# A change to a kernel

A Trainium2 kernel in raw Bass. Each change is traced through the code before it is run; then its result is given, and at the end why.

## The inputs

From the reference program:

~~~python
kernel_name = 'mk_lm_tower_d1_tok_ids768_r4_ca64c2'
~~~

The reference program's inputs, by name, type and shape:

~~~text
x: int32 [8, 256]
L0_tok_embedding: float32 [8000, 192]
L0_tok_pos_enc: float32 [256, 192]
L0_tok_ln_g: float32 [4, 192]
L0_tok_ln_b: float32 [4, 192]
L0_tok_Win: float32 [4, 384, 192]
L0_tok_b_in: float32 [4, 384]
L0_tok_convw: float32 [4, 192, 4]
L0_tok_convb: float32 [4, 192]
L0_tok_Wd: float32 [4, 192, 192]
L0_tok_bd: float32 [4, 192]
L0_tok_WB: float32 [4, 192, 192]
L0_tok_bB: float32 [4, 192]
L0_tok_WC: float32 [4, 192, 192]
L0_tok_bC: float32 [4, 192]
L0_tok_Wout: float32 [4, 192, 192]
L0_tok_bout: float32 [4, 192]
L0_attn_Wq: float32 [192, 64]
L0_attn_Wk: float32 [192, 64]
L0_attn_Wv: float32 [192, 192]
L0_attn_Wf: float32 [192, 64]
L0_attn_bf: float32 [64]
L0_attn_Wo: float32 [192, 192]
L0_attn_gamma: float32 [192]
L0_attn_beta: float32 [192]
L0_ffn_gamma_in: float32 [192]
L0_ffn_slots1: float32 [8, 16, 192]
L0_ffn_gamma2: float32 [8, 192]
L0_ffn_w_slot2: float32 [8, 192, 768]
L0_ffn_w1: float32 [8, 4, 192, 1024]
L0_ffn_b1: float32 [8, 4, 1024]
L0_ffn_w2: float32 [8, 4, 512, 192]
L0_ffn_b2: float32 [8, 4, 192]
~~~

## The kernel

This version passes the check below. Parts that the changes do not touch are left out, as marked.

~~~python
import concourse.bass as bass
from concourse import mybir
from contextlib import ExitStack
F32 = mybir.dt.float32
F32R = mybir.dt.float32r
I32 = mybir.dt.int32
ALU = mybir.AluOpType
ACT = mybir.ActivationFunctionType
AX = mybir.AxisListType
P = 128
B, S, D, LAYERS, KC, V = 8, 256, 192, 4, 4, 8000
T = B * S
# ... lines 13 to 19 left out
TPC = CH // P
# ... lines 21 to 27 left out
E1N, S1N, E2N, MN = 8, 16, 4, 4
NS = E1N * S1N
KE = E1N * E2N
# ... lines 31 to 39 left out
def blocks(nc, A, out, keep):
    with ExitStack() as ctx:
# ... lines 42 to 50 left out
        X = sb("X", [P, NT, D])
# ... lines 52 to 60 left out
        ident = sb("ident", [P, P])
# ... lines 62 to 78 left out
        keep.update(X=X, st=st, ident=ident, g2=g2, gin=gin, iavg=iavg, mhalf=mhalf, rz1=rz1, xn=xn,
# ... lines 80 to 143 left out
        MM, TP, OP = keep["MM"], keep["TP"], keep["OP"]
        s = {}
        for n in """ld_tok ld_p ld_c gat0 gat1 gat2 gat3 dw_u  dw_z dw_o dw_b init_x bou ident_ok pads pe_u pe_v
                 pe_z pe_bz pe_b pe_c pe_t pe_o pe_y    ac_u ac_tap ac_sig ac_sghi
                 ac_hhi ac_uchi ac_dec ac_xn ac_y ac_wu  ac_wz ac_wo lo_wu lo_wz lo_wo  dv_st dv_mv pl_rs pl_nb dv_conv dv_uclo dv_hlo dv_sglo dv_x dv_inp dv_scan dv_hc dv_idx ld_aw
                 ac_aw dv_aw pl_ac pl_cl pe_f pe_av pe_at pe_num pe_t2 pe_ao ac_f ac_eq ac_vs ac_xn2 ac_h2
# ... lines 150 to 168 left out
        def _(sp):
# ... lines 170 to 189 left out
        def add_beta(dv, l):
            ub = pc[:, l, 0, UB:UB + 3]
            return dv.tensor_tensor(ub, TP[0][:, 0:3], ub, ALU.add)
# ... lines 193 to 204 left out
        def _(pl):
            pl.memset(ident[:], 0.0).then_inc(s["ident_ok"], 1)
            pl.wait_ge(s["ident_ok"], 1)
            pl.affine_select(out=ident[:], in_=ident[:], compare_op=ALU.not_equal, fill=1.0, base=0,
# ... lines 209 to 356 left out
        def act_hi(ac, j):
            for h in range(H2):
# ... lines 359 to 361 left out
                ac.copy(hhi[0:PH[h], j % 2, h, :], TP[h][0:PH[h], :]).then_inc(s["ac_hhi"], 1)
# ... lines 363 to 396 left out
        def act_att(ac):
            ac.wait_ge(s["pl_ac"], 11)
            def values(a):
                if a >= 2:
                    ac.wait_ge(s["pe_num"], 2 * (a - 1))
                for t in range(2):
                    ac.wait_ge(s["pe_av"], 2 * a + t + 1)
                    ac.copy(vs[:, a % 2, 2 * t:2 * t + 2, 0:D], OP[t][:, 0:2 * D].rearrange("p (t d) -> p t d", t=2)
                            ).then_inc(s["ac_vs"], 1)
            for a in range(NC + 1):
# ... lines 407 to 413 left out
                else:
# ... lines 415 to 418 left out
                    for t in range(TPC):
                        ac.activation(xn2[:, t, :], OP[t // 2][:, (t % 2) * (D + 2):(t % 2) * (D + 2) + D], ACT.Identity,
                                      bias=nb2[:, t:t + 1], scale=s2[:, t:t + 1]).then_inc(s["ac_xn2"], 1)
                    if a == 3:
                        first["high"](ac, 0)
                    for h in range(H2):
# ... lines 425 to 428 left out
                        ac.activation(h2f[r, h, :], TP[h][r, :], ACT.Identity, bias=agb[r, h, 1:2],
# ... lines 430 to 443 left out
        def _(ac):
# ... lines 445 to 533 left out
        def dve_hlo(dv, j):
            for h in range(H2):
# ... lines 536 to 538 left out
                dv.tensor_tensor(hhi[P - DB:P, j % 2, 1, :] if h else hlo[:, j % 2, :], TP[h][0:PH[h], :],
# ... lines 540 to 579 left out
        def dve_att(dv):
            def norm(a):
                if a:
                    dv.wait_ge(s["dv_nb2"], a)
                for b in range(2):
                    dv.wait_ge(s["pe_num"], 2 * a + b + 1)
                    ds = OP[b][:, 0:2 * (D + 2)].rearrange("p (t w) -> p t w", t=2)[:, :, D]
                    start(dv.tensor_scalar(den[:, 2 * b:2 * b + 2], ds, 1e-6, None, ALU.add))
                    for t in range(2):
                        start(dv.bn_stats(st2[:, 2 * b + t, :], OP[b][:, t * (D + 2):t * (D + 2) + D]))
# ... lines 590 to 606 left out
                if a:
                    dv.wait_ge(s["ac_xn2"], TPC * a)
# ... lines 609 to 651 left out
        def _(dv):
# ... lines 653 to 696 left out
            for i in range(STEPS + 2):
# ... lines 698 to 721 left out
                if 2 <= i:
# ... lines 723 to 726 left out
                    for t in range(TPC):
                        dv.wait_ge(s["pe_o"], 2 * k + t // 2 + 1)
                        xx = X[:, TPC * kc + t, :]
                        dv.scalar_tensor_tensor(out=xx, in0=OP[t // 2][:, (t % 2) * D:(t % 2 + 1) * D], scalar=y[:, t:t + 1],
# ... lines 731 to 793 left out
        def pe_tr(pe, j):
# ... lines 795 to 797 left out
            for h in range(H2):
                for t in range(TPC):
                    r = pe.transpose(TP[h][0:PH[h], t * P:(t + 1) * P], xn[:, j % 2, t, h * P:h * P + PH[h]], ident[:])
                r.then_inc(s["pe_t"], 1)
        def pe_beta(pe, l, n):
            for h in range(H2):
                r = pe.matmul(TP[0][:, n:n + 1], wst["u"][0:PH[h], h, (UA, UV, VA)[n]], pc[0:PH[h], l, h, B_:B_ + 1],
# ... lines 805 to 807 left out
        def _(pe):
# ... lines 809 to 817 left out
            for i in range(STEPS + 2):
# ... lines 819 to 828 left out
                    five(pe, MM[1][:], *wu, UV, *x).then_inc(s["pe_u"], 1)
                if c == 3 and l + 1 < LAYERS:
                    pe.wait_ge(s["dv_phi"], 5 + l)
                if i <= STEPS:
                    pe_tr(pe, i + 1)
                if i < STEPS:
                    if i >= 2:
                        pe.wait_ge(s["dv_hc"], 2 * (i - 2) + 1)
                    five(pe, MM[2][:], *wu, VA, *x).then_inc(s["pe_v"], 1)
                if i == 0:
                    pe.wait_ge(s["dv_phi"], 2)
                    for h in range(H2):
                        r = pe.transpose(MM[3][:, h * NS:(h + 1) * NS], slots1[:, h * P:(h + 1) * P], ident[:])
                    r.then_inc(s["pe_ph"], 1)
                if i == STEPS + 1:
                    pe_keys(pe, 0)
                    pe_tr(pe, STEPS + 2)
                if 2 <= i:
                    k = i - 2
                    def sums(tiles):
                        for t in tiles:
                            for h in range(H2):
                                r = pe.matmul(MM[3][:, t:t + 1], hc[0:PH[h], k % 2, h, t * P:(t + 1) * P], ones[0:PH[h], 0:1],
                                              start=(h == 0), stop=(h == 1))
                        return r
                    pe.wait_ge(s["dv_hc"], 2 * (k + 1))
                    sums((0, 1))
                    pe.wait_ge(s["dv_sglo"], 2 * (k + 1))
                    pe.wait_ge(s["lo_wo"], k // NC + 1)
                    for t in range(TPC):
                        if k >= 1 and t % 2 == 0:
                            pe.wait_ge(s["dv_x"], TPC * (k - 1) + t + 2)
                        r = five(pe, OP[t // 2][:, (t % 2) * D:(t % 2 + 1) * D], whi["o"][k // NC % 2], wlo["o"][k // NC % 2], slice(0, D),
                                 sghi[:, k % 3], sglo[:, k % 3], slice(t * P, (t + 1) * P), rows=True)
                        if t % 2:
                            r.then_inc(s["pe_o"], 1)
                    sums((2, 3)).then_inc(s["pe_y"], 1)
                if i == STEPS + 1:
                    pe_keys(pe, 1)
                if 1 <= i <= STEPS:
                    k = i - 1
                    pe.wait_ge(s["dv_uclo"], 2 * (k + 1))
                    pe.wait_ge(s["lo_wz"], k // NC + 1)
                    x = (uchi[:, k % 2], uclo[:, k % 2], ALL)
                    z = whi["z"][k // NC % 2], wlo["z"][k // NC % 2]
                    if i == 1:
                        pe.wait_ge(s["dv_phi"], 4)
                    if i < STEPS:
                        pe.wait_ge(s["ac_u"], 2 * i + 1)
                    five(pe, MM[0][:], *z, BZ, *x).then_inc(s["pe_bz"], 1)
                    if k >= 1:
                        pe.wait_ge(s["ac_y"], k)
                    beta = c == 2 and l + 1 < LAYERS
                    if beta:
                        pe.wait_ge(s["dw_u"], 16 * (l + 2))
                        pe.wait_ge(s["dv_hlo"], 2 * (i + 2))
                        pe_beta(pe, l + 1, 0)
                    five(pe, MM[3][:], *z, ZA, *x).then_inc(s["pe_z"], 1)
                    if beta:
                        pe_beta(pe, l + 1, 1)
                    if i < STEPS:
                        pe.wait_ge(s["ac_sig"], 2 * i + 1)
                    five(pe, MM[1][:], *z, BA, *x).then_inc(s["pe_b"], 1)
                    if beta:
                        pe_beta(pe, l + 1, 2).then_inc(s["pe_ph"], 1)
                    if i < STEPS:
                        pe.wait_ge(s["ac_sig"], 2 * i + 2)
                    five(pe, MM[2][:], *z, CA, *x).then_inc(s["pe_c"], 1)
                    pe.wait_ge(s["ac_dec"], 2 * k + 2)
                    five(pe, MM[3][0:DB, :], *z, CB, *x).then_inc(s["pe_c"], 1)
            def values(a):
                j = STEPS + a
                if a == 0:
                    pe.wait_ge(s["dv_x"], TPC * STEPS)
                elif a == 1:
                    pe.wait_ge(s["ac_vs"], 2)
                else:
                    pe.wait_ge(s["ac_xn2"], TPC * (a - 1))
                for t in range(TPC):
                    r = five(pe, OP[t // 2][:, (t % 2) * D:(t % 2 + 1) * D], awhi, awlo, slice(2 * P, 2 * P + D),
# ... lines 909 to 915 stand in the diff
                pe.wait_ge(s["dv_as"], 2 * (a + 1))
                for t in range(TPC):
                    r = five(pe, MM[2 * (a % 2) + t // 2][:, (t % 2) * D:(t % 2 + 1) * D], awhi, awlo,
                             slice(2 * P + D, 2 * P + 2 * D), h2hi, h2lo, slice(t * P, (t + 1) * P), rows=True)
                    if t % 2:
                        r.then_inc(s["pe_ao"], 1)
            def match(a):
                m = 2 * (a % 2)
                if a >= 2:
                    pe.wait_ge(s["dv_xa"], 2 * (a - 1))
                pe.wait_ge(s["dv_qp"], a + 1)
                pe.wait_ge(s["dv_kp"], a + 1)
                for b in range(BPC):
                    q = lambda l0, l1: qp[:, a % 2, b * S + l0:b * S + l1]
                    k = lambda l0, l1: kp[:, a % 2, b * S + l0:b * S + l1]
                    pe.matmul(MM[m + b][:, 0:P], k(0, P), q(0, P), start=True, stop=True)
# ... lines 932 to 943 stand in the diff
                    r.then_inc(s["pe_t2"], 1)
            def mix(a):
                pe.wait_ge(s["ac_vs"], 2 * min(a + 2, NC))
                if a:
                    pe.wait_ge(s["ac_xn2"], TPC * a)
                for b in range(BPC):
                    pe.wait_ge(s["dv_as"], 2 * a + b + 1)
                    v = lambda t: vs[:, a % 2, 2 * b + t, 0:D + 1]
                    pe.matmul(OP[b][:, 0:D + 1], ast[:, b, 0, :], v(0), start=True, stop=True)
                    pe.matmul(OP[b][:, D + 2:2 * D + 3], ast[:, b, 2, :], v(0), start=True, stop=False)
                    pe.matmul(OP[b][:, D + 2:2 * D + 3], ast[:, b, 1, :], v(1), start=False, stop=True).then_inc(s["pe_num"], 1)
            for a in range(NC + 1):
                if a < NC:
                    match(a)
                if a == 0:
                    values(0)
                    values(1)
                    pe_tr(pe, STEPS + 3)
                if a == 3:
                    first["turn"](pe, 0)
                    mix(3)
                if a >= 1:
                    turn_out(a - 1)
                if 1 <= a and a + 1 < NC:
                    values(a + 1)
                if a < 3:
                    mix(a)
                if a + 2 < NC:
                    pe_keys(pe, a + 2)
                if a == NC:
                    first["by_slot"](pe, 0)
                    first["by_token"](pe, 0)
                if a >= 1:
                    out_proj(a - 1)
        run_mixture(block)
def mixture(nc, A, out, keep, ts):
    X, ident, g2, gin, iavg, mhalf, rz1 = (keep[k] for k in ("X", "ident", "g2", "gin", "iavg", "mhalf", "rz1"))
    xn, hhi, hlo, phihi, philo = (keep[k] for k in ("xn", "hhi", "hlo", "phihi", "philo"))
    mvx, lnx = keep["mvx"], keep["lnx"]
    MM, TP, OP = keep["MM"], keep["TP"], keep["OP"]
    with ExitStack():
        at = [keep["overlay"]]
        s = {"st_out": keep["st_out"]}
        for n in """ld_ws0 ld_ws1 ld_b1 ld_u0 ld_u1 ld_u2 ld_u3 ld_d0 ld_d1 ld_d2 ld_d3 st_o0 st_o1
                 f_nb f_xn f_xg f_tr f_hhi f_hlo f_lt f_l f_mx f_mxt f_e f_d f_etr f_dtr f_e1t f_dt f_z
                 f_sl sq_ok v2_ok pow_ok f_yn f_yt f_yte f_me g_se g_s g_n g_tr g_ev
                 h_l2 h_l2m h_tr h_mxc h_mxd h_c h_d h_cn h_dn h_dtr h_d2 h_sl h_sle h_w h_wt
                 x_up x_gl x_act x_down x_o y_o y_x""".split():
            s[n] = nc.alloc_semaphore(n)
        def sb(name, shape, dt=F32):
            size = 4
            for n in shape[1:]:
                size *= n
            t = nc.alloc_sbuf_tensor_at(name, shape, dt, offset=at[0])
            at[0] += (size + 31) // 32 * 32
            return t
        YN = sb("YN", [P, NG, D])
        ynT = sb("ynT", [DH, NG, H2, NS])
        meT_at = at[0]
        meT = sb("meT", [DH, H2, E1N, NG, MN])
        E1T = sb("E1T", [NS, T])
        first_at = at[0]
        xg = sb("xg", [P, 2, TPC, D])
        D1 = sb("D1", [P, CH])
        E1 = sb("E1", [P, TPC, NS])
        DT = sb("DT", [P, TPC, 2, NS])
        sq = sb("sq", [P, D])
        sm1 = sb("sm1", [P, 2, 10, 8])
        assert at[0] <= keep["attention_at"]
        at[0] = first_at
        sl2T = sb("sl2T", [P, H2, KE, MN, NG])
        se2T_at = at[0]
        se2T = sb("se2T", [DH, H2, NG, E1N, E2N, MN])
        work = at[0]
        wsl = sb("wsl", [DH, 2, H2, E2N * D])
        assert at[0] <= 229368
        se2n = sb("se2n", [P, 2, E2N, D])
        sq2 = sb("sq2", [P, D])
        sm2 = sb("sm2", [P, 2, 3, E2N])
        assert at[0] <= 229368
# ... lines 1024 to 1052 left out
        SL = (OP[0], OP[1], MM[3], MM[2])
        YT = (TP[0], TP[1], OP[0], OP[1])
        YO = (*MM, *TP, *OP)
# ... lines 1056 to 1090 left out
        def high(ac, a):
            for h in range(H2):
# ... lines 1093 to 1097 left out
                ac.copy(hhi[0:PH[h], a % 2, h, :], TP[h][0:PH[h], :]).then_inc(s["f_hhi"], 1)
# ... lines 1099 to 1112 left out
        def low(dv, a):
            for h in range(H2):
# ... lines 1115 to 1119 left out
                dv.tensor_tensor(hhi[P - DB:P, a % 2, 1, :] if h else hlo[:, a % 2, :], TP[h][0:PH[h], :],
# ... lines 1121 to 1135 left out
        def turn(pe, a):
            for t in range(TPC):
# ... lines 1138 to 1142 left out
                for h in range(H2):
                    r = pe.transpose(TP[h][0:PH[h], t * P:(t + 1) * P], xg[:, a % 2, t, h * P:h * P + PH[h]], ident[:])
# ... lines 1145 to 1171 left out
        def run(block):
            @block.sync
            def _(sp):
                sp.wait_ge(ts["dv_xa"], 2 * NC)
                for e in range(E1N):
# ... lines 1177 to 1180 left out
                sp.wait_ge(s["g_se"], E1N)
                sp.wait_ge(s["g_tr"], 2 * E1N)
# ... lines 1183 to 1205 left out
            def _(pl):
# ... lines 1207 to 1213 left out
                for e in range(E1N):
# ... lines 1215 to 1218 left out
                pl.wait_ge(s["g_tr"], 2 * E1N)
                pl.memset(blk[:], 0.0).then_inc(ts["pl_f"], 1)
                bv = blk[:].rearrange("p (e n) -> p e n", e=E1N)
                pl.wait_ge(ts["pl_f"], 7)
                pl.affine_select(out=bv, in_=bv, compare_op=ALU.is_ge, fill=BIG, base=0,
                                 pattern=[[-S1N, E1N], [0, S1N]], channel_multiplier=1).then_inc(ts["pl_f"], 1)
                pl.wait_ge(ts["pl_f"], 8)
                pl.affine_select(out=bv, in_=bv, compare_op=ALU.is_ge, fill=BIG, base=S1N - 1,
                                 pattern=[[S1N, E1N], [0, S1N]], channel_multiplier=-1).then_inc(ts["pl_f"], 1)
# ... lines 1228 to 1232 left out
            def _(ac):
# ... lines 1234 to 1261 left out
                for e in range(E1N + 1):
                    if e < E1N:
# ... lines 1264 to 1274 left out
                    if e:
                        ac.wait_ge(s["g_tr"], 2 * e - 1)
                        ac.copy(se2T[:, 0, :, e - 1].rearrange("p g q m -> p q g m"),
                                TP[0][0:DH, :].rearrange("p (q g m) -> p q g m", q=E2N, g=NG)).then_inc(s["g_ev"], 1)
# ... lines 1279 to 1297 left out
                for q in range(NQ):
# ... lines 1299 to 1309 left out
                    ac.copy(sl2T[:, 0, :, :, GQ * q:GQ * (q + 1)],
                            OP[0][:].rearrange("p (g k m) -> p k m g", g=GQ, k=KE)).then_inc(s["h_sle"], 1)
# ... lines 1312 to 1324 left out
            def _(dv):
                shift(dv, 3)
                bc = lambda ap, n: ap.unsqueeze(2).broadcast_to([P, ap.shape[1], n])
                for a in range(NC):
# ... lines 1329 to 1362 left out
                    for g in range(8):
                        dv.wait_ge(s["f_yte"], 8 * a + g + 1)
                        dv.tensor_copy(meT[:, :, :, 8 * a + g, :],
                                       YT[g % 4][0:DH, 0:2 * (P + 32)].rearrange("p (h n) -> p h n", h=2)[:, :, P:].rearrange(
                                           "p h (e m) -> p h e m", e=E1N)).then_inc(s["f_me"], 1)
                def copy_query(e):
                    dv.wait_ge(s["g_tr"], 2 * e + 2)
                    dv.tensor_copy(se2T[:, 1, :, e].rearrange("p g q m -> p q g m"),
                                   TP[1][0:DH, :].rearrange("p (q g m) -> p q g m", q=E2N, g=NG)).then_inc(s["g_s"], 1)
                for e in range(E1N):
                    p, m = e % 2, 2 * (e % 2)
                    dv.wait_ge(s["sq_ok"], 8 * NC + E2N * (e + 1))
                    dv.tensor_scalar(sm2[:, p, 0], sm2[:, p, 2], EL2, None, ALU.add).then_inc(s["v2_ok"], 1)
                    if e:
                        copy_query(e - 1)
                    dv.wait_ge(s["pow_ok"], 2 * NC + e + 1)
                    for q in range(E2N):
                        dv.tensor_scalar(se2n[:, p, q, :], MM[m + q // 2][:, (q % 2) * D:(q % 2 + 1) * D],
                                         sm2[:, p, 1, q:q + 1], RD, ALU.mult, ALU.mult).then_inc(s["g_n"], 1)
                copy_query(E1N - 1)
                dv.wait_ge(ts["pl_f"], 9)
                def logits2(q):
                    dv.wait_ge(s["h_l2"], q + 1)
                    if q >= 2:
                        dv.wait_ge(s["h_c"], GQ * (q - 1))
                        dv.wait_ge(s["h_tr"], q - 1)
                    m4 = MM[0][:].rearrange("p (g n) -> p g n", g=GQ)
                    dv.tensor_tensor(L2[:, q % 2], m4, blk[:].unsqueeze(1).broadcast_to([P, GQ, NS]), ALU.add).then_inc(s["h_l2m"], 1)
                    dv.wait_ge(s["h_l2m"], q + 1)
                    if q:
                        dv.wait_ge(s["h_c"], GQ * q)
                    link(dv.tensor_reduce(sm3[:, 0, :], L2[:, q % 2], AX.X, ALU.max))
                    dv.tensor_scalar(sm3[:, 1, :], sm3[:, 0, :], -1.0, None, ALU.mult).then_inc(s["h_mxc"], 1)
                    dv.wait_ge(s["h_tr"], q + 1)
                    if q:
                        dv.wait_ge(s["h_d"], GQ * q)
                    link(dv.tensor_reduce(sm3[:, 4, :], MM[1][:].rearrange("p (g n) -> p g n", g=GQ), AX.X, ALU.max))
                    dv.tensor_scalar(sm3[:, 5, :], sm3[:, 4, :], -1.0, None, ALU.mult).then_inc(s["h_mxd"], 1)
                logits2(0)
                for q in range(NQ):
                    dv.wait_ge(s["h_c"], GQ * (q + 1))
                    link(dv.reciprocal(sm3[:, 3, :], sm3[:, 2, :]))
                    e1 = E1T[:, q * GQ * GT:(q + 1) * GQ * GT].rearrange("p (g t) -> p g t", g=GQ)
                    dv.tensor_tensor(e1, e1, bc(sm3[:, 3, :], GT), ALU.mult).then_inc(s["h_cn"], 1)
                    dv.wait_ge(s["h_d"], GQ * (q + 1))
                    link(dv.reciprocal(sm3[:, 7, :], sm3[:, 6, :]))
                    if q:
                        dv.wait_ge(s["h_dtr"], q)
                    dv.tensor_tensor(D2n[:], D2T[:], bc(sm3[:, 7, :], NS), ALU.mult).then_inc(s["h_dn"], 1)
                    if q + 1 < NQ:
                        logits2(q + 1)
                    dv.wait_ge(s["h_sl"], q + 1)
                    for half in range(2):
                        r = dv.tensor_copy(sl2T[half * DB:(half + 1) * DB, 1, :, :, GQ * q:GQ * (q + 1)],
                                           OP[1][0:DB].rearrange("p (g k m) -> p k m g", g=GQ, k=KE))
                        if half:
                            r.then_inc(s["h_sle"], 1)
                dv.wait_ge(s["ld_b1"], 16)
                def bias2(k, n, edge):
                    dv.wait_ge(s["x_down"], k + 1)
                    dv.wait_ge(s[f"ld_d{n}"], (k + (NW - n)) * (32 // NW))
                    if edge >= 0 or n >= 2:
                        dv.wait_ge(s[f"st_o{n % 2}"], (k - n % 2) * 8)
                    dv.tensor_tensor(osb[:, n % 2, :], OP[n % 2][:, 0:D], b2b[n][:], ALU.add).then_inc(s["x_o"], 1)
                def act(k, n, edge):
                    dv.wait_ge(s["x_up"], k + 1)
                    if edge >= 0 or n >= 2:
                        dv.wait_ge(s["x_down"], k - 1)
                    for c in range(HID // P):
                        dv.wait_ge(s["x_gl"], k * (HID // P) + (c + 1))
                        dv.scalar_tensor_tensor(out=ac2[:, n % 2, c, :], in0=MM[2 * (n % 2)][:, c * P:(c + 1) * P],
                                                scalar=b1b[:, k, c:c + 1],
                                                in1=gl[:, n % 2, c, :], op0=ALU.add, op1=ALU.mult).then_inc(s["x_act"], 1)
                    if edge >= 0 or n >= 1:
                        bias2(k - 1, (n - 1) % NW, -1 if edge < 0 else 0)
                experts(dv, act)
                bias2(KE - 1, NW - 1, 0)
                for t in range(NT):
                    dv.wait_ge(s["y_o"], t // 2 + 1)
                    dv.scalar_tensor_tensor(out=X[:, t, :], in0=YO[t // 2][:, (t % 2) * D:(t % 2 + 1) * D], scalar=rz1[:, t:t + 1], in1=X[:, t, :],
# ... lines 1443 to 1448 stand in the diff
                        pe.wait_ge(s["f_yn"], 8 * a)
                    else:
                        pe.wait_ge(ts["dv_xa"], 2 * NC)
                    for t in range(TPC):
                        r = pe.transpose(MM[3][:, t * P:(t + 1) * P], D1[:, t * P:(t + 1) * P], ident[:])
                    r.then_inc(s["f_dtr"], 1)
                    pe.wait_ge(s["f_e"], TPC * (a + 1))
                    for t in range(TPC):
                        r = pe.transpose(MM[2][:, t * P:(t + 1) * P], E1[:, t, :], ident[:])
# ... lines 1458 to 1463 stand in the diff
                    for t in range(TPC):
                        if t == 3:
                            pe.wait_ge(s["f_e1t"], a + 1)
                        for g in range(2):
                            r = pe.matmul(SL[t][:, g * D:(g + 1) * D], DT[:, t, g, :], xg[:, a % 2, t, :], start=True, stop=True)
                        r.then_inc(s["f_sl"], 1)
# ... lines 1470 to 1475 stand in the diff
                        if g >= 4:
                            pe.wait_ge(s["f_me"], n - 3)
                        for h in range(H2):
# ... lines 1479 to 1487 stand in the diff
                        pe.wait_ge(s["f_me"], NG)
                        pe.wait_ge(s["f_e1t"], NC)
                    if e >= 2:
                        pe.wait_ge(s["g_n"], E2N * (e - 1))
                    for n in range(2):
                        for h in range(H2):
                            r = pe.matmul(MM[2 * (e % 2) + n][:, 0:2 * D], meT[:, h, e].rearrange("p g m -> p (g m)"),
                                          wsl[:, e % 2, h, 2 * n * D:2 * (n + 1) * D], start=(h == 0), stop=(h == 1))
                    r.then_inc(s["g_se"], 1)
                queries(0)
# ... lines 1498 to 1505 stand in the diff
                            pe.wait_ge(s["g_ev"] if h == 0 else s["g_s"], e)
                        for q in range(E2N):
                            r = pe.transpose(TP[h][0:DH, q * P:(q + 1) * P], se2n[:, e % 2, q, h * DH:(h + 1) * DH], ident[:])
                        r.then_inc(s["g_tr"], 1)
                warm(OP[0], 4)
                pe.wait_ge(s["g_ev"], E1N)
                pe.wait_ge(s["g_s"], E1N)
                def match(q):
                    if q:
                        pe.wait_ge(s["h_l2m"], q)
                    for g in range(GQ):
                        n = GQ * q + g
                        for h in range(H2):
                            r = pe.matmul(MM[0][:, g * NS:(g + 1) * NS], ynT[:, n, h, :],
                                          se2T[:, h, n].rearrange("p e q m -> p (e q m)"), start=(h == 0), stop=(h == 1))
                    r.then_inc(s["h_l2"], 1)
                def match_turn(q):
                    pe.wait_ge(s["h_l2m"], q + 1)
                    if q:
                        pe.wait_ge(s["h_d"], GQ * q)
                    for g in range(GQ):
                        r = pe.transpose(MM[1][:, g * NS:(g + 1) * NS], L2[:, q % 2, g, :], ident[:])
                    r.then_inc(s["h_tr"], 1)
                match(0)
                warm(TP[0], 5)
                match_turn(0)
                for q in range(NQ):
                    if q + 1 < NQ:
                        match(q + 1)
                    else:
                        warm(TP[0], 9)
                    pe.wait_ge(s["h_cn"], q + 1)
                    if q:
                        pe.wait_ge(s["h_wt"], q)
                    for g in range(GQ):
                        n = GQ * q + g
                        r = pe.matmul(MM[3][:, g * GT:(g + 1) * GT], C2[:, q % 2, g, :], E1T[:, n * GT:(n + 1) * GT],
                                      start=True, stop=True)
                    r.then_inc(s["h_w"], 1)
                    pe.wait_ge(s["h_dn"], q + 1)
                    if q:
                        pe.wait_ge(s["h_d2"], q)
                    for g in range(GQ):
                        r = pe.transpose(MM[2][:, g * NS:(g + 1) * NS], D2n[:, g, :], ident[:])
                    r.then_inc(s["h_dtr"], 1)
                    if q + 1 < NQ:
                        match_turn(q + 1)
                    else:
                        warm(TP[0], 3)
                    pe.wait_ge(s["h_d2"], q + 1)
                    if q:
                        pe.wait_ge(s["h_sle"], 2 * q)
                    for g in range(GQ):
                        for h in range(H2):
                            n = GQ * q + g
                            if h == 0:
                                pe.matmul(OP[0][:, g * NS:(g + 1) * NS], YN[:, n, 0:P], D2[:, q % 2, g, :], start=True, stop=True)
                            else:
                                r = pe.matmul(OP[1][0:DB, g * NS:(g + 1) * NS], YN[:, n, P:D], D2[:, q % 2, g, :],
                                              start=True, stop=True)
                    r.then_inc(s["h_sl"], 1)
                def up(k, n, edge):
                    pe.wait_ge(s[f"ld_u{n}"], (k + (NW - n)) * (16 // NW))
                    if edge >= 0 or n >= 2:
                        pe.wait_ge(s["x_act"], (k - 1) * (HID // P))
                    x = sl2T[:, :, k].rearrange("p h m g -> p h (m g)")
                    for c in range(HID // P):
                        cs = slice(c * P, (c + 1) * P)
                        for half in (1, 0):
                            pe.matmul(MM[2 * (n % 2) + half][:, cs], w1b[n][:, half * HID + c * P:half * HID + (c + 1) * P], x[:, 0],
                                      start=(c == 0), stop=False)
                    for c in range(HID // P):
                        cs = slice(c * P, (c + 1) * P)
                        for half in (1, 0):
                            rows = slice(half * DB, half * DB + DB)
                            r = pe.matmul(MM[2 * (n % 2) + half][:, cs], w1b[n][rows, 2 * HID + c * P:2 * HID + (c + 1) * P], x[rows, 1],
                                          start=False, stop=(c == HID // P - 1))
                    r.then_inc(s["x_up"], 1)
                def expert(k, n, edge):
                    if edge <= 0 or n < NW - 1:
# ... lines 1586 to 1590 left out
                    for c in range(HID // P):
                        r = pe.matmul(OP[n % 2][:, 0:D], ac2[:, n % 2, c, :], w2b[n][:, c, :], start=(c == 0), stop=(c == 3))
                    r.then_inc(s["x_down"], 1)
                warm(TP[0], 6)
# ... lines 1595 to 1598 left out
                warm(MM[2], 14)
                for n in range(2):
                    pe.wait_ge(s[f"st_o{n}"], 8 * (KE - 2))
                    pe.wait_ge(s[f"ld_ws{n}"], 8 * E1N + 16)
# ... lines 1603 to 1612 left out
def build(nc, A, out):
    with ExitStack() as ctx:
        def ps(name):
            return ctx.enter_context(nc.psum_tensor(name, [P, 512], F32))
        keep = {
            "st_out": ctx.enter_context(nc.semaphore("st_out")),
            "MM": [ps(f"mm{k}") for k in range(4)],
            "TP": [ps(f"tp{h}") for h in range(2)],
            "OP": [ps(f"op{h}") for h in range(2)],
# ... lines 1622 to 1677 left out
~~~

## The check

Each version is built for the chip and then run in the instruction-level simulator with its race detector on. The run must end, and the outputs must be finite and agree with the reference within bounds. A version can fail by a data race, a semaphore race, a deadlock, NaN or inf, wrong values, a read of memory that it has not written, or a refusal by the build. The simulator fills memory that was never written with NaN and refuses most reads of bytes that still belong to an earlier tile.

## Change 1, to the kernel above

~~~diff
--- before.py
+++ after.py
@@ -909,7 +909,11 @@
                              hhi[:, j % 2], hlo[:, j % 2], slice(t * P, (t + 1) * P), rows=True)
                     if t % 2:
                         r.then_inc(s["pe_av"], 1)
+            def warm(bank, n):
+                for _ in range(n):
+                    pe.matmul(bank[:, 0:P], ident[:], ident[:], start=True, stop=True)
             def out_proj(a):
+                warm(MM[2 * (a % 2)], (0, 0, 18, 6)[a])
                 pe.wait_ge(s["dv_h2lo"], 2 * (a + 1))
                 pe.wait_ge(s["dv_qk"], min(a + 3, NC))
                 pe.wait_ge(s["dv_cum"], min(a + 3, NC))
@@ -932,12 +936,13 @@
                     pe.matmul(MM[m + b][:, 2 * P:3 * P], k(0, P), q(P, S), start=True, stop=True)
                     pe.matmul(MM[m + b][:, P:2 * P], k(P, S), q(P, S), start=True, stop=True).then_inc(s["pe_at"], 1)
             def turn_out(a):
-                pe.wait_ge(s["ac_xn2"], TPC * (a + 1))
                 pe.wait_ge(s["dv_hlo"], 2 * (STEPS + NC))
                 if a:
                     pe.wait_ge(s["ac_h2"], 2 * a)
                 if a >= 2:
                     pe.wait_ge(first["f_hlo"], 2)
+                warm(TP[0], (8, 5, 0, 0)[a])
+                pe.wait_ge(s["ac_xn2"], TPC * (a + 1))
                 for h in range(H2):
                     for t in range(TPC):
                         r = pe.transpose(TP[h][0:PH[h], t * P:(t + 1) * P], xn2[:, t, h * P:h * P + PH[h]], ident[:])
@@ -1443,6 +1448,9 @@
                                             op0=ALU.mult, op1=ALU.add).then_inc(s["y_x"], 1)
             @block.tensor
             def _(pe):
+                def warm(bank, n):
+                    for _ in range(n):
+                        pe.matmul(bank[:, 0:P], ident[:], ident[:], start=True, stop=True)
                 for a in range(NC):
                     pe.wait_ge(s["f_d"], 8 * (a + 1))
                     if a:
@@ -1458,6 +1466,8 @@
                     r.then_inc(s["f_etr"], 1)
                     if a + 1 < NC:
                         turn(pe, a + 1)
+                    if a == 0:
+                        warm(OP[0], 9)
                     pe.wait_ge(s["f_dt"], 2 * (a + 2))
                     if a:
                         pe.wait_ge(s["f_me"], 8 * a)
@@ -1470,6 +1480,7 @@
                     if a + 1 < NC:
                         by_slot(pe, a + 1)
                         by_token(pe, a + 1)
+                    warm(TP[0], (0, 6, 0, 12)[a])
                     for g in range(8):
                         n = 8 * a + g
                         pe.wait_ge(s["f_yn"], n + 1)
@@ -1479,9 +1490,6 @@
                             r = pe.matmul(YT[g % 4][0:DH, h * (P + 32):(h + 1) * (P + 32)], YN[:, n, h * DH:(h + 1) * DH], iavg[:],
                                           start=True, stop=True)
                         r.then_inc(s["f_yt"], 1)
-                def warm(bank, n):
-                    for _ in range(n):
-                        pe.matmul(bank[:, 0:P], ident[:], ident[:], start=True, stop=True)
                 def queries(e):
                     pe.wait_ge(s[f"ld_ws{e % 2}"], 16 * (e // 2 + 1))
                     if e == 0:
@@ -1498,8 +1506,7 @@
                 for e in range(E1N):
                     if e + 1 < E1N:
                         queries(e + 1)
-                    else:
-                        warm(OP[0], 10)
+                    warm(OP[0], 8 if e == 0 else 10 if e + 1 == E1N else 0)
                     pe.wait_ge(s["g_n"], E2N * (e + 1))
                     for h in range(H2):
                         if e:
~~~

### Trace

1. Hunks in order:
   - Attention PE: `warm` is defined, writing columns 0:128 of a bank from `ident`. `out_proj(a)` gains warm on MM[0] at a=2 (18 matmuls) and MM[2] at a=3 (6), ahead of three or more waits.
   - `turn_out`: the `ac_xn2` wait moves below the others, after warm on TP[0] (8 at a=0, 5 at a=1).
   - Mixture PE: the `warm` definition moves to the top of the body.
   - a=0: 9 warms on OP[0] before the `f_dt` wait.
   - Warm on TP[0] before the g loop (6 at a=1, 12 at a=3).
   - Old `warm` definition removed.
   - Query loop: 8 warms on OP[0] at e=0; 10 at e=7 as before.
   No semaphore is incremented by any warm.

2. Operands and names. `ident` is a [128,128] tile that PE transposes have read since the first steps, so it is written long before. Output is [128,128] fp32, 512 bytes of a 2 KiB bank, legal for TensorE. The first `warm` is bound before the a loop calls `out_proj` and `turn_out`; the second before its first use. No SBUF is added.

3. `out_proj(2)`, MM[0]: is a reader still active? `match(2)` overwrote MM[0] and MM[1] in trip 2 after `dv_xa` >= 2, which frees `out_proj(0)`. Its scores become `ast`, and `mix(2)` in the same trip waited on `dv_as` 5 and 6. Trip 3 runs `match(3)` on MM[2] and MM[3], then `mix(3)`, `turn_out(2)` and this warm. The waits now behind it ask `dv_qk` and `dv_cum` for min(5,4)=4, which `out_proj(1)` already met, and `dv_as` for 6, already met. Only `dv_h2lo` is new, and it guards the SBUF operands. MM[0] is drained.

4. `out_proj(3)`, MM[2]: `match(3)` last wrote it among the printed lines; `mix(3)` waited on `dv_as` 7 and 8. `by_slot(0)` and `by_token(0)` stand in between with their banks left out. The old `out_proj(3)` wrote MM[2] after the same already-met waits plus `dv_h2lo` 8, which concerns h2. Nothing printed ties a reader of those logits to it, so no conflict follows.

5. Could warm clear `has_written` bits under an open group? The Trainium skill's PSUM page says a first matmul clears bits over the whole bank in the quadrants it writes. At each call the earlier groups in that bank have closed, and the next real matmuls or transposes there start afresh. No partial sum is exposed.

6. `turn_out(0)`, TP[0]: the last writer is `pe_tr(STEPS + 3)` in trip 0. The wait `dv_hlo` >= 2*(STEPS+4) still precedes the warm. `dve_hlo` reads TP and subtracts the high half that ACT copied from TP, so both readers are behind it. For a=1 `ac_h2` >= 2 also precedes, covering the ACT reads of TP for `h2f`. Does moving `ac_xn2` expose anything? It guards xn2, read by the transposes, and it still stands before them. It names OP reads, not TP. The waits only change order on PE, and warms block nothing, so no cycle arises.

7. Mixture a=0, OP[0]: the last attention writer is `mix(3)`. ACT's xn2 activations are the later readers, using statistics that DVE took from OP. `turn_out(3)` waited `ac_xn2` >= 16, so both engines are finished. The first SL matmul comes after the warm on the same queue, and the skill says MATMULs complete in program order.

8. TP[0] at a=1: `turn(pe, 2)` wrote TP. `by_slot(2)` and `by_token(2)` come before warm and consume `hhi` and `hlo`, whose `low` is the last TP reader; their wait lines are left out, but the data need implies them. Old YT reads of a=0 are closed by `f_me` >= 8. At a=3 no `turn` or `by_slot` runs; the last users are YT g=0 and g=4 of a=2, and `f_me` >= 24 covers DVE, with ACT behind it by `f_yte`.

9. Query e=0, OP[0]: YT[2] used it at a=3, g=2 and g=6. `queries(0)` waited `f_me` >= NG, 32 chunks. Middle trips pass 0; e=7 keeps 10. The `g_n` wait afterwards is unchanged.

10. Weighing: each added write lands in a bank whose readers PE has already awaited. The riskiest is TP[0] at a=1, resting on the left-out waits in `by_slot`/`by_token`; next is MM[2] in `out_proj(3)`, closed by `pe.wait_ge(s["dv_as"], 2 * a + b + 1)` in `mix(3)`. A pass is forecast, with a PSUM race as the remaining risk.

Verdict before the run: it passes the check (chance of passing: 88 in 100).

### Result

The version passed the check. It also gave the right result on a Trainium2 chip.

## Why change 1 passed

A near version failed with a data race:

~~~text
PsumBankConflict: PSUM bank conflict (core 0): Activation READ(mm0) and the earlier PE WRITE(mm0) both use PSUM bank 0, partitions 0-31, and nothing orders them: the earlier instruction is PE instruction #1366 and engine Activation is only synchronized with PE instructions through #1356.
Prior Instruction I-4778 :  PE Matmult out=[dt.float32@mm0_set:[[512, 128], [1, 128]]] in=[dt.float32@ident_58_set:[[128, 128], [1, 128]], dt.float32@ident_58_set:[[128, 128], [1, 128]]] start_tensor_calc=True stop_tensor_calc=True tile_size=(128, 128) tile_position=(0, 0) 
[cut]
~~~

From that version to this one:

~~~diff
--- before.py
+++ after.py
@@ -937,6 +937,4 @@
                     pe.matmul(MM[m + b][:, P:2 * P], k(P, S), q(P, S), start=True, stop=True).then_inc(s["pe_at"], 1)
             def turn_out(a):
-                warm(MM[2 * (a % 2)], (8, 5, 0, 0)[a])
-                pe.wait_ge(s["ac_xn2"], TPC * (a + 1))
                 pe.wait_ge(s["dv_hlo"], 2 * (STEPS + NC))
                 if a:
@@ -944,4 +942,6 @@
                 if a >= 2:
                     pe.wait_ge(first["f_hlo"], 2)
+                warm(TP[0], (8, 5, 0, 0)[a])
+                pe.wait_ge(s["ac_xn2"], TPC * (a + 1))
                 for h in range(H2):
                     for t in range(TPC):
~~~

The easiest place to break is the warm in `turn_out(0)`, which runs in trip 1 right after `match(1)`. In this version it writes `TP[0]`, and `pe.wait_ge(s["dv_hlo"], 2 * (STEPS + NC))` stands before it, so the split of the last `pe_tr` output is complete when the bank is overwritten.

The near version put `warm(MM[2 * (a % 2)], (8, 5, 0, 0)[a])` first, ahead of every wait of `turn_out`. At a=0 that is 8 matmuls into `mm0`. The message names an `ident` by `ident` matmul writing `mm0` as PE #1366, and an Activation read synchronized only through #1356. The read is likely of `pe_keys(pe, 2)` output, issued at the end of trip 0; that body is left out and the message does not name the read's source.

In `out_proj(2)` the `MM[0]` warm is safe: `match(2)` took the bank after its waits, `mix(2)` waited `dv_as` 5 and 6, and `out_proj(1)` met `dv_qk` and `dv_cum` at 4. No `pe_keys` follows trip 1.

The deciding rule, from the message and the Trainium skill's PSUM page, is that two engines touching one bank and quadrant need an ordering even for a matmul whose result nobody uses.

The trace in hindsight. The forecast was right. Step 6 decided it: `dv_hlo` stands ahead of the `TP[0]` warm, and `ac_xn2` guards xn2 and can follow. Step 3 rightly found the `dv_qk`, `dv_cum` and `dv_as` waits of `out_proj(2)` already met. Step 3's "MM[0] is drained" leaves `pe_keys` out of the account, though the `dv_qk` and `dv_cum` values it recounts support the conclusion. Step 8 rested on left-out lines of `by_slot` and `by_token` for a=1, and step 4 left their banks open. The pass settles those doubts for the simulator, and the right result on the chip agrees for that run.

To carry over. When dummy matmuls are added to keep TensorE busy, find for each target bank the last real writer and every engine still reading it, and check that PE has already waited for those readers before the first dummy. When a bank is shared by several phases, include the helper issued at the end of the previous trip.
